# A change to a kernel

A Trainium2 kernel in raw Bass. Each change is traced through the code before it is run; then its result is given, and at the end why.

## The inputs

The reference program's inputs, by name, type and shape:

~~~text
x: float32 [8, 128, 512]
ctx_4096: float32 [8, 128, 512]
mask_BxSxS2_bk0: bool [8, 128, 128]
L0_attn_Wq: float32 [512, 512]
L0_attn_Wk: float32 [128, 512]
L0_attn_Wv: float32 [128, 512]
L0_attn_Wo: float32 [512, 512]
L0_xattn_position_bias: float32 [32, 128, 128]
L0_xattn_ln_weight: float32 [512]
L0_xattn_w_q: float32 [4096, 512]
L0_xattn_w_k: float32 [4096, 512]
L0_xattn_w_v: float32 [4096, 512]
L0_xattn_w_out: float32 [512, 4096]
L0_ffn_W_base: float32 [512, 512]
L0_ffn_b_base: float32 [512]
L0_ffn_lora_A: float32 [16, 8, 512]
L0_ffn_lora_B: float32 [16, 512, 8]
L0_ffn_router_W: float32 [16, 512]
L0_ffn_router_b: float32 [16]
L0_ffn_domain_prior: float32 [16]
L0_ffn_active: int32 [4]
~~~

## The kernel

This version passes the check below. Parts that the changes do not touch are left out, as marked.

~~~python
from contextlib import ExitStack
from dataclasses import dataclass
from typing import Any, Callable
import numpy as np
import concourse.bass as bass
from concourse import mybir
ALU = mybir.AluOpType
ACT = mybir.ActivationFunctionType
AX_X = mybir.AxisListType.X
F32 = mybir.dt.float32
F32R = mybir.dt.float32r
I32 = mybir.dt.int32
U8 = mybir.dt.uint8
P = 128
B, T, D = 8, 128, 512
KC = D // P
# ... lines 17 to 23 left out
HALF = B // 2
# ... lines 25 to 31 left out
PARTS = ((0, 0), (0, 1), (1, 0))
NE = E * RK + E
EXPERT_INPUTS = ("wbase", "war", "wB", "b_base")
def gate(nc, spare):
    nc.vector.memset(spare, 0.0)
class Chain:
    def __init__(self, eng, sem, start):
        self.eng, self.sem, self.start, self.n = eng, sem, start, 0
# ... lines 40 to 62 left out
class Memory:
    def __init__(self, nc, whole):
# ... lines 65 to 70 left out
        self.xnT = split(left, whole, "xnT", [P, KC, B * T])
        self.acc = left(whole, "acc", [P, B, D])
        self.stage = left(whole, "stage", [P, KC * B * T])
        self.ident = left(whole, "ident", [P, P])
        self.spare = left(whole, "spare", [P, 4])
# ... lines 76 to 90 left out
        self.stx, self.mvx, self.rstx = (left(whole, "st_x", [P, B, 6]), left(whole, "mv_x", [P, B, 2]),
                                         left(whole, "rstd_x", [P, B]))
        self.sty, self.mvy, self.rsty = (left(whole, "st_y", [P, B, 6]), left(whole, "mv_y", [P, B, 2]),
                                         left(whole, "rstd_y", [P, B]))
        self.nmry = left(whole, "minus_mean_rstd", [P, B])
        with ExitStack() as first:
# ... lines 97 to 99 left out
            self.wout = split(left, first, "wout1", [P, KC, D])
            self.onT = split(left, first, "onT", [P, KC, T])
            self.y, self.x1, self.xn = (left(first, n, [P, D]) for n in ("y1", "x1", "xn"))
            self.on = left(first, "on", [P, H1, DH1])
            self.lnw = left(first, "lnw", [P, D])
            self.causal = left(first, "causal", [P, T])
            self.v1 = left(first, "v1", [P, 4, G1, DH1 + 1])
            self.wq = split(right, first, "wq1", [P, KC, D])
# ... lines 108 to 110 left out
            self.rot_a, self.rot_b, self.rot = (right(first, n, [P, D + KV1]) for n in ("rot_a", "rot_b", "rot"))
# ... lines 112 to 119 left out
        left(whole, "rest_of_k3T1", [P, D])
        self.at = split(left, whole, "at", [P, 2, HG, HALF * T])
        self.wo = split(left, whole, "wo", [P, HG, D])
        self.o_raw = left(whole, "o_raw", [P, HG, D])
# ... lines 124 to 130 left out
        def sem(name):
            return whole.enter_context(nc.semaphore(name))
# ... lines 133 to 143 left out
def self_attention(nc, a, sem, banks, mem):
    acc, stage, ident, spare, xnT = mem.acc, mem.stage, mem.ident, mem.spare, mem.xnT
# ... lines 146 to 150 left out
    on, onT, y, x1, xn = mem.on, mem.onT, mem.y, mem.x1, mem.xn
    minus_half, eps, mx, nmx, rs, st, mv, cols = (mem.half1, mem.eps1, mem.mx1, mem.nmx1, mem.rs, mem.st, mem.mv,
                                                  mem.cols)
    wq_raw = stage[:, 0:KC * D].rearrange("p (c n) -> p c n", c=KC)
    wkv_raw = stage[:, KC * D:KC * (D + 2 * KV1)].rearrange("p (c n) -> p c n", c=KC)
    wout_raw = acc[:, 0:KC, :]
# ... lines 157 to 175 left out
    s_y, s_bn, s_mv, s_r, s_x1, s_acc = (sem("a_" + n) for n in ("y", "bn", "mean_var", "inverse_roots", "x1", "acc"))
# ... lines 177 to 203 left out
    def gpsimd(pool):
# ... lines 205 to 210 left out
        def xT_lo(b):
            pool.wait_ge(s_xhi, b + 1)
            at_least(pool, s_q, b - 1)
            nc.gpsimd.tensor_tensor(xT[1][:, b % 2], xT_raw[:], f32(xT[0][:, b % 2]), ALU.subtract).then_inc(s_xlo, 1)
        def inverse_roots(b):
            link = Chain(pool, c_pool, 4 * b)
            pool.wait_ge(s_mv, b + 1)
            link.link(nc.gpsimd.tensor_tensor(cols[:, 0:1], mv[:, 1:2], eps[:], ALU.add))
            link.link(nc.gpsimd.tensor_tensor(cols[:, 0:1], cols[:, 0:1], minus_half[:], ALU.pow))
            link.link(nc.gpsimd.tensor_tensor(cols[:, 1:2], cols[:, 0:1], cols[:, 0:1], ALU.mult))
            nc.gpsimd.tensor_tensor(cols[:, 1:2], cols[:, 1:2], mv[:, 1:2], ALU.mult).then_inc(c_pool, 1)
            assert link.n == 3
            pool.wait_ge(c_pool, 4 * b + 4)
            nc.gpsimd.tensor_tensor(cols[:, 2:3], cols[:, 1:2], eps[:], ALU.add).then_inc(s_r, 1)
# ... lines 225 to 230 left out
        def step(t, j):
            if j % 2 == 0 and live(t - 2):
                n = (t - 2) * G1 + j
                pool.wait_ge(s_mx, n + 1)
                nc.gpsimd.tensor_tensor(sm[:, j % 2], sm[:, j % 2],
                                        mx[:, j % 2].rearrange("p (r one) -> p r one", one=1)
                                        .broadcast_to([P, R1, T]), ALU.subtract).then_inc(s_sub, 1)
            if j == 0 and live(t - 4):
                inverse_roots(t - 4)
            if j == (3 if t == 1 else 5) and live(t):
# ... lines 241 to 243 left out
                nc.gpsimd.tensor_tensor(rot[:], rot_a[:], rot_b[:], ALU.add).then_inc(s_rot, 1)
            if j == 7 and live(t):
                pool.wait_ge(s_hi3, t + 1)
                nc.gpsimd.tensor_tensor(q3[:, :, 2 * DH1:3 * DH1],
                                        rot[:, 0:D].rearrange("p (h d) -> p h d", d=DH1),
                                        q3[:, :, 0:DH1], ALU.subtract).then_inc(s_q3lo, 1)
            if j == 3 and live(t - 4):
                b = t - 4
                pool.wait_ge(s_x1, b + 1)
                nc.gpsimd.tensor_tensor(acc[:, b], x1[:], x1[:], ALU.add).then_inc(s_acc, 1)
# ... lines 254 to 258 left out
            if j == 7 and t == 2:
                pool.wait_ge(s_wo1, KC)
                nc.gpsimd.dma_start(acc[:], a["x"]).then_inc(s_res, 16)
                nc.gpsimd.dma_start(stage[:], a["cT"]).then_inc(s_stage, 16)
        return step
    def scalar(act):
# ... lines 265 to 268 left out
        def stack_copy(b, m, nth):
# ... lines 270 to 274 left out
            g = slice(4 * (m - 4), 4 * (m - 4) + 4)
# ... lines 276 to 287 left out
        def step(t, j):
# ... lines 289 to 305 left out
            if j == (6 if late(t) else 2) and live(t - 4):
                b = t - 4
                act.wait_ge(s_xnT, b + 1)
                nc.scalar.copy(xnT[0][:, :, b * T:(b + 1) * T],
# ... lines 310 to 319 left out
            if j == 6 and live(t):
                act.wait_ge(s_rot, t + 1)
                at_least(act, s_t3, 6 * t)
                nc.scalar.copy(k3[:, :, 0, 0:DH1].bitcast(F32R),
                               rot[:, D:D + KV1].rearrange("p (g d) -> p g d", d=DH1)).then_inc(s_khi, 1)
                nc.scalar.copy(q3[:, :, 0:2 * DH1].bitcast(F32R).rearrange("p h (two d) -> p h two d", two=2),
                               rot[:, 0:D].rearrange("p (h one d) -> p h one d", one=1, d=DH1)
                               .broadcast_to([P, H1, 2, DH1])).then_inc(s_hi3, 1)
        return step
    def vector(dve):
        dve.wait_ge(s_whi, 1)
        nc.vector.tensor_tensor(wkv[1][:], wkv_raw, f32(wkv[0][:]), ALU.subtract).then_inc(s_wkv, 1)
        for i in range(2):
            dve.wait_ge(s_whi, 2 + i)
            nc.vector.tensor_tensor(wq[1][:, 2 * i:2 * i + 2], wq_raw[:, 2 * i:2 * i + 2],
                                    f32(wq[0][:, 2 * i:2 * i + 2]), ALU.subtract).then_inc(s_wq, 1)
        dve.wait_ge(s_rope, 16)
        dve.wait_ge(s_fill, 1)
        def turn(ps, lo, n, tab):
# ... lines 339 to 344 left out
            nc.vector.tensor_tensor(ra, src, table(0, 0, DH1), ALU.mult)
            nc.vector.tensor_tensor(rb[:, :, 0:half], src[:, :, half:DH1], table(1, 0, half), ALU.mult)
            return nc.vector.tensor_tensor(rb[:, :, half:DH1], src[:, :, 0:half], table(1, half, DH1), ALU.mult)
        def normalise(b, i):
            o = o_bank[i][:, 0:HB * (DH1 + 1)].rearrange("p (h d) -> p h d", d=DH1 + 1)
            hs = slice(i * HB, (i + 1) * HB)
# ... lines 351 to 353 left out
            nc.vector.tensor_tensor(on[:, hs, :], o[:, :, 0:DH1],
                                    rs[:, hs].rearrange("p (h one) -> p h one", one=1)
                                    .broadcast_to([P, HB, DH1]), ALU.mult).then_inc(s_on, 1)
        def step(t, j):
            if live(t - 2):
# ... lines 359 to 361 left out
                gate(nc, spare[:, j % 2:j % 2 + 1])
                for r in range(R1):
                    ins = nc.vector.tensor_tensor_reduce(
                        sm[:, j % 2, r], SA[:, r * T:(r + 1) * T], causal[:], 1.0, MASKED,
                        ALU.add, ALU.max, mx[:, j % 2, r:r + 1])
                ins.then_inc(s_mx, 1)
                if j % 2 == 1:
                    dve.wait_ge(s_mx, n + 1)
                    nc.vector.tensor_scalar(nmx[:], mx[:, 1], -1.0, None, ALU.mult).then_inc(s_neg, 1)
            if j == 1 and live(t):
                dve.wait_ge(s_kv, t + 1)
                at_least(dve, s_rot, t)
                turn(KVB, D, KV1, 2)
# ... lines 375 to 377 left out
            if j == (2 if late(t) else 1) and live(t - 4):
# ... lines 379 to 381 left out
                nc.vector.tensor_scalar(x1[:], y[:], mv[:, 0:1], cols[:, 0:1], ALU.subtract, ALU.mult)\
                    .then_inc(s_x1, 1)
                dve.wait_ge(s_x1, b + 1)
                nc.vector.scalar_tensor_tensor(out=xn[:], in0=x1[:], scalar=cols[:, 3:4], in1=lnw[:],
                                               op0=ALU.mult, op1=ALU.mult).then_inc(s_xn, 1)
            if j == 3 and live(t - 3):
                normalise(t - 3, 1)
            if j == (7 if late(t) else 3) and live(t - 4):
                b = t - 4
                dve.wait_ge(s_xnhi, b + 1)
                nc.vector.tensor_tensor(xnT[1][:, :, b * T:(b + 1) * T],
                                        KVB[:].rearrange("p (c t) -> p c t", c=KC),
                                        f32(xnT[0][:, :, b * T:(b + 1) * T]), ALU.subtract).then_inc(s_xnlo, 1)
            if j == 4 and live(t):
                dve.wait_ge(s_q, t + 1)
                turn(QB, 0, D, 0).then_inc(s_rq, 1)
# ... lines 398 to 404 left out
            if t == 2:
                for c in WOUT_PIECES.get(j, ()):
                    dve.wait_ge(s_wohi, 1)
                    nc.vector.tensor_tensor(wout[1][:, c], wout_raw[:, c], f32(wout[0][:, c]), ALU.subtract)\
                        .then_inc(s_wo1, 1)
            if j == 5 and live(t - 3):
                b = t - 3
                dve.wait_ge(s_onhi, b + 1)
                nc.vector.tensor_tensor(onT[1][:], KVB[:].rearrange("p (c t) -> p c t", c=KC), f32(onT[0][:]),
                                        ALU.subtract).then_inc(s_onlo, 1)
            if j == 6 and live(t):
                dve.wait_ge(s_khi, t + 1)
                nc.vector.tensor_copy(k3[:, :, 0, 2 * DH1:3 * DH1], k3[:, :, 0, 0:DH1])
                nc.vector.tensor_tensor(k3[:, :, 0, DH1:2 * DH1],
                                        rot[:, D:D + KV1].rearrange("p (g d) -> p g d", d=DH1),
                                        k3[:, :, 0, 0:DH1], ALU.subtract).then_inc(s_k3a, 1)
# ... lines 421 to 424 left out
            if j == 7 and live(t - 3):
# ... lines 426 to 428 left out
                nc.vector.tensor_tensor(y[:], QB[:], acc[:, b], ALU.add).then_inc(s_y, 1)
                dve.wait_ge(s_y, b + 1)
                nc.vector.bn_stats(st[:], y[:]).then_inc(s_bn, 1)
                dve.wait_ge(s_bn, b + 1)
                gate(nc, spare[:, 2:3])
                nc.vector.bn_aggr(mv[:], st[:]).then_inc(s_mv, 1)
        return step
    def tensor(pe, kT_taken):
        def four(bank, blocks):
            for k, blk in enumerate(blocks):
                ins = nc.tensor.transpose(bank[:, k * T:(k + 1) * T], blk, ident[:])
            return ins
        def x_times(b, out, w, lo, n):
            return product(nc, out, [[(xT[p][:, b % 2, c, :], w[q][:, c, lo:lo + n]) for c in range(KC)]
                                     for p, q in PARTS])
# ... lines 444 to 519 left out
        def step(t, j):
# ... lines 521 to 542 left out
            if j == (0 if t == 1 else 2) and 0 < t < B:
                at_least(pe, s_y, t - 3)
                at_least(pe, s_rq, t)
                x_times(t, QB[:, 0:D // 2], wq, 0, D // 2)
            if j == (0 if t == 1 else 3) and 0 < t < B:
                x_times(t, QB[:, D // 2:D], wq, D // 2, D // 2).then_inc(s_q, 1)
# ... lines 549 to 569 left out
            if j == 6 and live(t - 3):
# ... lines 571 to 576 left out
                product(nc, QB[:], [[(onT[p][:, c, :], wout[q][:, c, :]) for c in range(KC)]
                                    for p, q in PARTS]).then_inc(s_wout, 1)
# ... lines 579 to 581 left out
def product(nc, out, parts, start=True):
    pairs = [p for part in parts for p in part]
    for i, (lhs, rhs) in enumerate(pairs):
        ins = nc.tensor.matmul(out, lhs, rhs, start=start and i == 0, stop=i == len(pairs) - 1)
    return ins
def layer(nc, a, sem, banks, mem, prev_a, out_d):
    with ExitStack() as ctx:
        xnT, acc, stage, ident, spare = mem.xnT, mem.acc, mem.stage, mem.ident, mem.spare
        cT, mask8, mask, qk_raw, v_raw, o_raw = mem.cT, mem.mask8, mem.mask, mem.qk_raw, mem.v_raw, mem.o_raw
        wqk, wv, wo, bias, bm, qT, kT, v = mem.wqk, mem.wv, mem.wo, mem.bias, mem.bm, mem.qT, mem.kT, mem.v
        sm, pr, prT, at = mem.sm, mem.pr, mem.prT[:, 0], mem.at
        mx, nmx, sums, rsum = mem.mx, mem.nmx, mem.sums, mem.rsum
        small, active, active_f, hit, prior_eps = mem.small, mem.active, mem.active_f, mem.hit, mem.prior_eps
        router_b, prior, iota = (small[n] for n in ("router_b", "prior", "iota"))
        count, logit0, minus_half, eps = mem.count, mem.logit0, mem.half2, mem.eps2
        logit, nmax, alpha, asum = mem.logit, mem.nmax, mem.alpha, mem.asum
        stx, mvx, rstx, sty, mvy, rsty, nmry = mem.stx, mem.mvx, mem.rstx, mem.sty, mem.mvy, mem.rsty, mem.nmry
        QB, KVB, TA, SA, SB_, PT1, O0, O1 = banks
        S = [SB_, PT1]
        PQ, PK, PT, PO = TA, QB, O1, KVB
        PX = [O0, SA]
        LAST = B + 2
        at0, views = 0, {}
        for name in EXPERT_INPUTS:
            n0 = a[name].shape[1]
            views[name] = stage[:, at0:at0 + n0]
            at0 += n0
        wb_raw = views["wbase"].rearrange("p (c n) -> p c n", c=KC)
        war_raw = views["war"].rearrange("p (c n) -> p c n", c=KC)
        wB, b_base = views["wB"], views["b_base"]
        wb = [cT[i][:, :, 0:D] for i in range(2)]
        war = [cT[i][:, :, D:D + NE] for i in range(2)]
        x2 = qk_raw[0][:].rearrange("p q c j -> p (q c j)").rearrange("p (i d) -> p i d", i=2)
        upool = qk_raw[1][:].rearrange("p q c j -> p (q c j)")
        u = upool[:, 0:2 * P].rearrange("p (i e r) -> p i e r", i=2, r=RK)
        uT = upool[:, 2 * P:4 * P]
        y2 = v_raw[:].rearrange("p c j -> p (c j)").rearrange("p (i d) -> p i d", i=2)
        first_v_raw = qk_raw[1][:].rearrange("p q c j -> p (q c j)").rearrange("p (c j) -> p c j", c=KC)
        first_qk1_raw = qk_raw[0][:]
        PIECES = 4
        def piece(ap, k):
# ... lines 623 to 628 stand in the diff
        e_bnx, e_mvx, e_vex, e_rx = sem("c_bn_x"), sem("c_mean_var_x"), sem("c_var_eps_x"), sem("c_rstd_x")
        e_bny, e_mvy, e_vey, e_pwy, e_ry = (sem("c_" + n) for n in ("bn_y", "mean_var_y", "var_eps_y", "rstd_y", "shift_y"))
        e_x2, e_xb, e_xt, e_xh, e_xl = (sem("c_" + n) for n in ("x2", "x2_bias", "x2_transposed", "x2T_hi", "x2T_lo"))
        e_ar, e_lg, e_e, c_soft, e_u, e_ut, e_uc = (sem("c_" + n) for n in (
            "experts_a", "logits", "alpha_exp", "soft_chain", "u", "u_transposed", "uT"))
        e_base, e_y, e_o, e_st = sem("c_sum"), sem("c_y"), sem("c_o"), sem("c_stored")
        SOFT = 6
        s_mask_in, s_experts_in = sem("b_mask_in"), sem("b_experts_in")
        s_chi, s_clo = sem("b_ctx_hi"), sem("b_ctx_lo")
        s_mask = sem("b_mask")
        s_qk_in = [sem(f"b_qk{i}_in") for i in range(HG)]
        s_v_in, s_o_in, s_bias_in = sem("b_v_in"), sem("b_o_in"), sem("b_bias_in")
        s_wqk_h = [sem(f"b_wqk{i}_hi") for i in range(HG)]
        s_wqk = [sem(f"b_wqk{i}") for i in range(HG)]
        s_wv_h, s_wv = sem("b_wv_hi"), sem("b_wv")
        s_wo_h, s_wo = sem("b_wo_hi"), sem("b_wo")
        s_bm = sem("b_bias_mask")
        s_q, s_k, s_qT, s_kT = sem("b_q"), sem("b_k"), sem("b_qT"), sem("b_kT")
        s_v, s_vc = sem("b_v"), sem("b_v_copied")
        s_s, s_nm, s_e, s_p = sem("b_scores"), sem("b_negmax"), sem("b_exp"), sem("b_probs")
        s_t, s_prT, s_pv = sem("b_probs_transposed"), sem("b_prT"), sem("b_pv")
        s_ah, s_al = sem("b_at_hi"), sem("b_at_lo")
        s_out, s_acc = sem("b_out"), sem("b_acc")
        c_dve = sem("b_dve_chain")
        DVE_CHAIN = 3
        block = ctx.enter_context(nc.Block())
        def one(ap, g):
            return ap[bass.ds(g, 1)]
        def groups(eng, step):
            step(0, True, False)
            with eng.Fori(1, NG - 1) as g:
                step(g, False, False)
            step(NG - 1, False, True)
        def old_out(g, s, first):
            if first:
                return None
            return (B * (g - 1), B * (g - 1) + HALF, B * (g - 1) + HALF, B * g)[s]
        @block.sync
        def _(sp):
            def load_qk(i, g):
                sp.dma_start(qk_raw[i][:], one(a["wqk"], g)[:, :, i].rearrange("g p q c j -> p (g q) c j"))\
                    .then_inc(s_qk_in[i], 16)
            def load_v(g):
# ... lines 672 to 677 left out
            load_qk(0, 0)
            sp.dma_start(first_v_raw, one(a["wv"], 0).rearrange("g p c j -> p (g c) j")).then_inc(s_v_in, 16)
            for n0 in ("router_b", "prior", "iota"):
                sp.dma_start(small[n0][:], a[n0]).then_inc(e_small, 16)
            sp.dma_start(active[:], a["active"].partition_broadcast(P)).then_inc(e_act_in, 16)
            sp.wait_ge(s_wqk[0], 1)
            sp.dma_start(first_qk1_raw, one(a["wqk"], 0)[:, :, 1].rearrange("g p q c j -> p (g q) c j"))\
                .then_inc(s_qk_in[1], 16)
            sp.wait_ge(prev_a.s_s, B * G1)
            sp.dma_start(mask8[:], a["mask"]).then_inc(s_mask_in, 16)
            load_bias(0)
            sp.wait_ge(prev_a.s_xnT, B)
            load_o(0)
            sp.wait_ge(s_clo, PIECES)
            def next_group(g, between=None):
                sp.wait_ge(s_wv, g + 1)
                load_v(g + 1)
                sp.wait_ge(s_wqk[0], g + 1)
                load_qk(0, g + 1)
                sp.wait_ge(s_wqk[1], g + 1)
                load_qk(1, g + 1)
                if between is not None:
                    between()
                sp.wait_ge(s_wo, g + 1)
                load_o(g + 1)
                sp.wait_ge(s_bm, TILES * g + TILES)
                load_bias(g + 1)
            def load_experts():
                at = 0
                for name in EXPERT_INPUTS:
                    n = a[name].shape[1]
                    sp.dma_start(stage[:, at:at + n], a[name]).then_inc(s_experts_in, 16)
                    at += n
            next_group(0, load_experts)
            with sp.Fori(1, NG - 1) as g:
                next_group(g)
            for b in range(B):
                sp.wait_ge(e_o, b + 1)
                sp.dma_start(out_d[b * T:(b + 1) * T, :], acc[:, b]).then_inc(e_st, 16)
            sp.wait_ge(e_st, 16 * B)
        @block.gpsimd
        def _(pool):
            def bias_mask(g, s, first):
                n = TILES * g + s
                if s == 0:
                    pool.wait_ge(s_bias_in, 16 * g + 16)
                if not first or s >= 2:
                    pool.wait_ge(s_nm, n - 1)
                nc.gpsimd.tensor_tensor(bm[:, s % 2], mask[:, HALF * (s // HG):HALF * (s // HG + 1), :],
                                        bias[:, s % HG:s % HG + 1, :].broadcast_to([P, HALF, T]), ALU.add)\
                    .then_inc(s_bm, 1)
            def rstd_x(p):
                pool.wait_ge(e_mvx, 2 * p + 2)
                nc.gpsimd.tensor_tensor(rstx[:, 2 * p:2 * p + 2], mvx[:, 2 * p:2 * p + 2, 1], eps[:], ALU.add)\
                    .then_inc(e_vex, 1)
                pool.wait_ge(e_vex, p + 1)
                nc.gpsimd.tensor_tensor(rstx[:, 2 * p:2 * p + 2], rstx[:, 2 * p:2 * p + 2], minus_half[:], ALU.pow)\
                    .then_inc(e_rx, 1)
            def add_bias(b):
                pool.wait_ge(e_x2, b + 1)
                nc.gpsimd.tensor_tensor(acc[:, b], x2[:, b % 2], b_base, ALU.add).then_inc(e_xb, 1)
            def rstd_y(b):
                pool.wait_ge(e_mvy, b + 1)
                nc.gpsimd.tensor_tensor(rsty[:, b:b + 1], mvy[:, b, 1:2], eps[:, 0:1], ALU.add).then_inc(e_vey, 1)
                pool.wait_ge(e_vey, b + 1)
                nc.gpsimd.tensor_tensor(rsty[:, b:b + 1], rsty[:, b:b + 1], minus_half[:, 0:1], ALU.pow)\
                    .then_inc(e_pwy, 1)
                pool.wait_ge(e_pwy, b + 1)
                nc.gpsimd.tensor_scalar(nmry[:, b:b + 1], mvy[:, b, 0:1], rsty[:, b:b + 1], -1.0, ALU.mult, ALU.mult)\
                    .then_inc(e_ry, 1)
            nc.gpsimd.memset(eps[:], LN_EPS)
            nc.gpsimd.memset(minus_half[:], -0.5).then_inc(e_half, 1)
            pool.wait_ge(e_half, 1)
            step_a = prev_a.gpsimd(pool)
            def hi_c(k):
# ... lines 753 to 803 left out
        def _(act):
# ... lines 805 to 846 left out
            def hi_x2(b):
                act.wait_ge(e_xt, b + 1)
                nc.scalar.copy(xnT[0][:, :, b * T:(b + 1) * T], XT[b % 2][:].rearrange("p (c t) -> p c t", c=KC))\
# ... lines 850 to 853 left out
            def copy_uT(p):
                act.wait_ge(e_ut, p + 1)
                nc.scalar.copy(uT, UT[:, 0:2 * T]).then_inc(e_uc, 1)
            def last_norm(b):
                act.wait_ge(e_ry, b + 1)
                nc.scalar.activation(acc[:, b], y2[:, b % 2], ACT.Identity, bias=nmry[:, b:b + 1],
                                     scale=rsty[:, b:b + 1]).then_inc(e_o, 1)
            def step(g, first, last):
                for s in range(TILES):
# ... lines 863 to 890 left out
                    if s == 1 and last:
                        act.wait_ge(s_experts_in, 16 * len(EXPERT_INPUTS))
                        act.wait_ge(s_k, TILES * NG - 2)
                        for c in range(KC):
                            nc.scalar.copy(wb[0][:, c], wb_raw[:, c]).then_inc(e_wbh, 1)
# ... lines 896 to 907 left out
                            nc.scalar.activation(hit[:, 0:1], mem.half1[:], ACT.Exp).then_inc(e_lp, 1)
                        copy_k(n + 1, s + 1)
                    if not (last and s == TILES - 1):
                        copy_prT(n - 1, False)
                    b = (HALF + 2 * s) % B
                    c = 2 * n + HALF
                    has_v = not (last and s in (1, 3))
                    used = (None if first else TILES * g) if s < 2 else TILES * g + 2
                    if last and s == 2:
                        b, c, used = B - 2, B * NG - 2, TILES * g
                    if has_v:
                        copy_v(c, b, used)
                    at_hi(n - 1, (s - 1) % TILES, old_out(g, s, first))
                    if has_v:
                        copy_v(c + 1, b + 1, used)
                if last:
                    n = TILES * NG
                    copy_prT(n - 1, False)
                    at_hi(n - 1, TILES - 1, B * (NG - 1))
                    for b in range(4):
                        hi_x2(b)
                    exp_alpha(0)
                    exp_alpha(1)
                    copy_uT(0)
                    hi_x2(4)
                    hi_x2(5)
                    copy_uT(1)
                    exp_alpha(2)
                    hi_x2(6)
                    hi_x2(7)
                    last_norm(0)
                    last_norm(1)
                    exp_alpha(3)
                    copy_uT(2)
# ... lines 942 to 948 stand in the diff
                nc.scalar.copy(v[:, b:b + 2, :].rearrange("p b n -> p (b n)"), PQ[:]).then_inc(s_vc, 2)
            step_a = prev_a.scalar(act)
            for t in range(LAST):
                for j in range(G1):
                    step_a(t, j)
                    if t == LAST - 1 and j == 2:
                        copy_q(0, 0)
                    if t == LAST - 1 and j == 4:
                        copy_k(0, 0)
                    if t == LAST - 1 and j == 6:
                        copy_two_v(0)
            step_a(LAST, 0)
            step_a(LAST, 1)
            copy_two_v(2)
            step_a(LAST, 2)
            groups(act, step)
        @block.vector
        def _(dve):
            def lo(parts, raw, s_h, s_done, count):
                dve.wait_ge(s_h, count)
                nc.vector.tensor_tensor(parts[1][:], raw[:], f32(parts[0][:]), ALU.subtract).then_inc(s_done, 1)
            def masked_scores(n, s, first, link):
                dve.wait_ge(s_s, n + 1)
                dve.wait_ge(s_bm, n + 1)
                if not first or s >= 2:
                    dve.wait_ge(s_e, n - 1)
                gate(nc, spare[:, s % 2:s % 2 + 1])
                for k in range(HALF):
                    ins = nc.vector.tensor_tensor_reduce(sm[:, s % 2, k], S[s % 2][:, k * T:(k + 1) * T],
                                                         bm[:, s % 2, k], 1.0, FLOOR, ALU.add, ALU.max,
                                                         mx[:, s % 2, k:k + 1])
                link.link(ins)
                nc.vector.tensor_scalar(nmx[:, s % 2], mx[:, s % 2], -1.0, None, ALU.mult).then_inc(s_nm, 1)
            def normalise(n, s, link):
# ... lines 983 to 985 left out
                nc.vector.tensor_tensor(pr[:, s % 2], pr[:, s % 2],
                                        rsum[:, s % 2].rearrange("p (b one) -> p b one", one=1)
                                        .broadcast_to([P, HALF, T]), ALU.mult).then_inc(s_p, 1)
            def at_lo(n, s):
                dve.wait_ge(s_ah, n + 1)
                nc.vector.tensor_tensor(at[1][:, s // HG, s % HG], PO[:], f32(at[0][:, s // HG, s % HG]),
                                        ALU.subtract).then_inc(s_al, 1)
            def accumulate(n, j, b):
                dve.wait_ge(s_out, 2 * n - HALF + j + 1)
                dve.wait_ge(s_acc, 2 * n - HALF)
                nc.vector.tensor_tensor(acc[:, b], acc[:, b], PX[b % 2][:], ALU.add).then_inc(s_acc, 1)
            def stats_x(b):
                dve.wait_ge(s_acc, B * (NG - 1) + b + 1)
                nc.vector.bn_stats(stx[:, b], acc[:, b]).then_inc(e_bnx, 1)
                dve.wait_ge(e_bnx, b + 1)
                gate(nc, spare[:, 2:3])
                nc.vector.bn_aggr(mvx[:, b], stx[:, b]).then_inc(e_mvx, 1)
            def norm_x(b):
                dve.wait_ge(e_rx, b // 2 + 1)
                if b >= 2:
                    dve.wait_ge(e_xt, b - 1)
                    dve.wait_ge(e_xb, b - 1)
                nc.vector.tensor_scalar(x2[:, b % 2], acc[:, b], mvx[:, b, 0:1], rstx[:, b:b + 1], ALU.subtract,
                                        ALU.mult).then_inc(e_x2, 1)
            def lo_x2(b):
                tok = slice(b * T, (b + 1) * T)
                dve.wait_ge(e_xh, b + 1)
                nc.vector.tensor_tensor(xnT[1][:, :, tok], XT[b % 2][:].rearrange("p (c t) -> p c t", c=KC),
                                        f32(xnT[0][:, :, tok]), ALU.subtract).then_inc(e_xl, 1)
# ... lines 1015 to 1018 left out
            def soft(p):
# ... lines 1020 to 1022 left out
                link.link(nc.vector.tensor_tensor(logit[:], ar[:, :, E * RK:NE], wide(logit0[:], E), ALU.add))
                link.link(nc.vector.tensor_reduce(nmax[:], logit[:], AX_X, ALU.max))
                nc.vector.tensor_tensor(logit[:], logit[:], tall(nmax[:]), ALU.subtract).then_inc(e_lg, 1)
                dve.wait_ge(e_e, p + 1)
                link.link(nc.vector.tensor_tensor(alpha[:], alpha[:], wide(count[:], E), ALU.mult))
                link.link(nc.vector.reduce_sum(asum[:], alpha[:], AX_X))
                link.link(nc.vector.reciprocal(asum[:], asum[:]))
                link.link(nc.vector.scalar_tensor_tensor(out=alpha[:], in0=alpha[:], scalar=SCALING,
                                                         in1=tall(asum[:]), op0=ALU.mult, op1=ALU.mult))
# ... lines 1032 to 1034 left out
                nc.vector.tensor_tensor(u, ar[:, :, 0:E * RK].rearrange("p i (e r) -> p i e r", r=RK),
                                        alpha[:].rearrange("p i (e one) -> p i e one", one=1)
                                        .broadcast_to([P, 2, E, RK]), ALU.mult).then_inc(e_u, 1)
            def sum_y(b):
                dve.wait_ge(e_base, b + 1)
                dve.wait_ge(e_xb, b + 1)
                if b >= 2:
                    dve.wait_ge(e_o, b - 1)
                nc.vector.tensor_tensor(y2[:, b % 2], BASE[b % 3][:], acc[:, b], ALU.add).then_inc(e_y, 1)
                dve.wait_ge(e_y, b + 1)
                nc.vector.bn_stats(sty[:, b], y2[:, b % 2]).then_inc(e_bny, 1)
                dve.wait_ge(e_bny, b + 1)
                gate(nc, spare[:, 3:4])
                nc.vector.bn_aggr(mvy[:, b], sty[:, b]).then_inc(e_mvy, 1)
            def experts_constants():
# ... lines 1050 to 1054 left out
                for k in range(1, EA):
                    pre.link(nc.vector.tensor_scalar(hit[:], iota[:], active_f[:, k:k + 1], None, ALU.is_equal))
                    pre.link(nc.vector.tensor_tensor(count[:], count[:], hit[:], ALU.add))
                pre.link(nc.vector.tensor_tensor(logit0[:], logit0[:], router_b[:], ALU.add))
                pre.link(nc.vector.tensor_scalar(hit[:], count[:], 0.0, MASKED, ALU.is_equal, ALU.mult))
                pre.link(nc.vector.tensor_tensor(logit0[:], logit0[:], hit[:], ALU.add))
            def step(g, first, last):
                for s in range(TILES):
# ... lines 1063 to 1081 left out
                    if s == 3 and last:
                        dve.wait_ge(e_warh, 1)
                        nc.vector.tensor_tensor(war[1], war_raw, f32(war[0]), ALU.subtract).then_inc(e_war, 1)
# ... lines 1085 to 1088 left out
                    if s == 1 and last:
                        for c in range(KC):
                            dve.wait_ge(e_wbh, c + 1)
                            nc.vector.tensor_tensor(wb[1][:, c], wb_raw[:, c], f32(wb[0][:, c]), ALU.subtract)\
# ... lines 1093 to 1101 left out
                    if first and s == 2:
                        dve.wait_ge(e_small, 48)
                        nc.vector.tensor_scalar(prior_eps[:], prior[:], PRIOR_EPS, None, ALU.add).then_inc(e_pe, 1)
                    if first and s == TILES - 1:
                        experts_constants()
                if last:
                    n = TILES * NG
                    at_lo(n - 1, TILES - 1)
                    norm_x(0)
                    norm_x(1)
                    stats_x(2)
                    lo_x2(0)
                    lo_x2(1)
                    stats_x(3)
                    accumulate(n, 0, 4)
                    norm_x(2)
                    norm_x(3)
                    accumulate(n, 1, 5)
                    stats_x(4)
                    stats_x(5)
                    soft(0)
                    accumulate(n, 2, 6)
                    lo_x2(2)
                    lo_x2(3)
                    accumulate(n, 3, 7)
                    norm_x(4)
                    norm_x(5)
                    soft(1)
                    stats_x(6)
                    stats_x(7)
                    lo_x2(4)
                    lo_x2(5)
                    norm_x(6)
                    norm_x(7)
                    sum_y(0)
                    sum_y(1)
                    soft(2)
                    lo_x2(6)
                    lo_x2(7)
# ... lines 1141 to 1148 stand in the diff
                    .then_inc(s_clo, 1)
            def first_lo(parts, raw, s_h, s_done):
                dve.wait_ge(s_h, 1)
                nc.vector.tensor_tensor(parts[1][:], raw, f32(parts[0][:]), ALU.subtract).then_inc(s_done, 1)
            step_a = prev_a.vector(dve)
            for t in range(LAST):
                for j in range(G1):
                    step_a(t, j)
                    if t == LAST - 2 and j == 3:
                        first_lo(wqk[0], qk_raw[0][:], s_wqk_h[0], s_wqk[0])
                    if t == LAST - 2 and j in (5, 7):
                        lo_c((j - 5) // 2)
                    if t == LAST - 1 and j == 0:
                        first_lo(wv, first_v_raw, s_wv_h, s_wv)
                    if t == LAST - 1 and j in (2, 3):
                        lo_c(j)
                    if t == LAST - 1 and j == 5:
                        first_lo(wqk[1], first_qk1_raw, s_wqk_h[1], s_wqk[1])
            step_a(LAST, 1)
            step_a(LAST, 3)
            dve.wait_ge(s_mask_in, 16)
            nc.vector.tensor_scalar(mask[:], mask8[:], -1.0, -MASKED, ALU.add, ALU.mult).then_inc(s_mask, 1)
            groups(dve, step)
        @block.tensor
        def _(pe):
            def project_q(g, m):
                i, half = m % HG, m // HG
                tok = slice(half * HALF * T, (half + 1) * HALF * T)
                pe.wait_ge(s_wqk[i], g + 1)
                product(nc, PQ[:], [[(wqk[i][p][:, 0, c], xnT[q][:, c, tok]) for c in range(KC)] for p, q in PARTS])\
                    .then_inc(s_q, 1)
            def project_k(g, m, bank=PK):
                i, half = m % HG, m // HG
                pe.wait_ge(s_wqk[i], g + 1)
                tok = slice(half * HALF * T, (half + 1) * HALF * T)
                product(nc, bank[:], [[(wqk[i][p][:, 1, c], cT[q][:, c, tok]) for c in range(KC)] for p, q in PARTS])\
                    .then_inc(s_k, 1)
            def project_v(b):
                product(nc, PX[b % 2][:, 0:HG * DH2],
                        [[(cT[p][:, c, b * T:(b + 1) * T], wv[q][:, c, :]) for c in range(KC)] for p, q in PARTS])\
                    .then_inc(s_v, 1)
            def first_project(w, part):
                other, out = ((xnT, PQ), (cT, PK))[w]
                pairs = [(wqk[0][p][:, w, c], other[q][:, c, 0:HALF * T]) for p, q in PARTS for c in range(KC)]
                half = len(pairs) // 2
                for i in range(part * half, (part + 1) * half):
                    ins = nc.tensor.matmul(out[:], *pairs[i], start=i == 0, stop=i == len(pairs) - 1)
                if part == 1:
                    ins.then_inc((s_q, s_k)[w], 1)
            def first_project_v(b):
                product(nc, PQ[:, (b % 2) * HG * DH2:(b % 2 + 1) * HG * DH2],
                        [[(cT[p][:, c, b * T:(b + 1) * T], wv[q][:, c, :]) for c in range(KC)] for p, q in PARTS])\
# ... lines 1201 to 1228 left out
            def scores(n, s, first):
# ... lines 1230 to 1233 left out
                for k in range(HALF):
                    tok = slice(k * T, (k + 1) * T)
# ... lines 1236 to 1253 left out
            def output(b, half, fresh=None):
                tok = slice((b - half * HALF) * T, (b - half * HALF + 1) * T)
                for i in range(HG):
                    for p, q in PARTS:
                        if fresh is not None and i == HG - 1 and (p, q) == PARTS[0]:
# ... lines 1259 to 1261 left out
                        ins = nc.tensor.matmul(PX[b % 2][:], at[p][:, half, i, tok], wo[q][:, i, :],
                                               start=i == 0 and (p, q) == PARTS[0],
                                               stop=i == HG - 1 and (p, q) == PARTS[-1])
                ins.then_inc(s_out, 1)
            def transpose_x2(b):
# ... lines 1267 to 1269 left out
                else:
                    pe.wait_ge(e_xl, b - 1)
                for c in range(KC):
                    ins = nc.tensor.transpose(XT[b % 2][:, c * T:(c + 1) * T], x2[:, b % 2, c * P:(c + 1) * P], ident[:])
                ins.then_inc(e_xt, 1)
            def x2_times(out, b, w, stop):
                pairs = [(xnT[p][:, c, b * T:(b + 1) * T], w[q][:, c, :]) for p, q in PARTS for c in range(KC)]
                for i, (lhs, rhs) in enumerate(pairs):
                    ins = nc.tensor.matmul(out, lhs, rhs, start=i == 0, stop=stop and i == len(pairs) - 1)
                return ins
            def experts_a(p):
                if p == 0:
                    pe.wait_ge(e_war, 1)
                if p < 2:
                    pe.wait_ge(s_nm, TILES * NG - 1 + p)
                else:
                    pe.wait_ge(e_u, p - 1)
                for i in range(2):
                    pe.wait_ge(e_xl, 2 * p + i + 1)
                    ins = x2_times(AR[p % 2][:, i * NE:(i + 1) * NE], 2 * p + i, war, True)
                ins.then_inc(e_ar, 1)
            def base(b):
                if b == 0:
                    pe.wait_ge(e_wb, KC)
                    pe.wait_ge(s_al, TILES * NG)
                elif b < 3:
                    pe.wait_ge(s_acc, B * NG - 2 + b)
                else:
                    pe.wait_ge(e_y, b - 2)
                pe.wait_ge(e_xl, b + 1)
                x2_times(BASE[b % 3][:], b, wb, False)
            def transpose_u(p):
                pe.wait_ge(e_u, p + 1)
                if p == 0:
                    pe.wait_ge(s_prT, TILES * NG)
                else:
                    pe.wait_ge(e_uc, p)
                for i in range(2):
                    ins = nc.tensor.transpose(UT[:, i * T:(i + 1) * T], u[:, i].rearrange("p e r -> p (e r)"), ident[:])
                ins.then_inc(e_ut, 1)
            def experts_b(b):
# ... lines 1311 to 1316 stand in the diff
                    if first and s < 2:
                        first_tiles(s)
                        continue
                    sp = (s - 1) % TILES
                    had_out = not (first and s < 3)
                    scores(n, s, first)
                    if not (last and s == TILES - 1):
                        project_q(g if s < TILES - 1 else g + 1, (s + 1) % TILES)
                        project_k(g if s < TILES - 1 else g + 1, (s + 1) % TILES)
                    transposes(n - 1, sp)
                    v_ready = B * g if s == 0 else B * g + HALF * (sp // HG + 1)
                    def out(j):
                        if j == 0 and s == 2:
                            pe.wait_ge(s_wo, g + 1)
                        output((HALF + 2 * s + j) % B, 0 if s >= 2 else 1, n if j == 0 and s in (0, 2) else None)
                    if last and s in (1, 3):
                        for j in range(2):
                            pe.wait_ge(s_acc, 2 * n - 5 + j)
                            out(j)
                            if j == 0:
                                pv(n - 1, sp, v_ready, False)
                        continue
                    moved = last and s == 2
                    for j in range(2):
                        b = B - 2 + j if moved else (HALF + 2 * s + j) % B
                        pe.wait_ge(s_wv, g + 1 if s < 2 or moved else g + 2)
                        if had_out:
                            pe.wait_ge(s_acc, 2 * n - 5 + j)
                        pe.wait_ge(s_vc, 2 * n + (1 if moved else 3) + j)
                        project_v(b)
                        if j == 0:
                            pv(n - 1, sp, v_ready, False)
                    for j in range(2):
                        pe.wait_ge(s_vc, 2 * n + HALF + j + (-1 if moved else 1))
                        out(j)
                if last:
                    n = TILES * NG
                    transposes(n - 1, TILES - 1)
                    pv(n - 1, TILES - 1, B * NG, False)
                    for j in range(HALF):
                        pe.wait_ge(s_acc, 2 * n - 5 + j)
                        output(HALF + j, 1, n if j == 0 else None)
                        if j == 0:
                            transpose_x2(0)
                            transpose_x2(1)
                        if j == 1:
                            experts_a(0)
                            transpose_x2(2)
                            transpose_x2(3)
                    experts_a(1)
                    base(0)
                    transpose_u(0)
                    transpose_x2(4)
                    transpose_x2(5)
                    base(1)
                    experts_b(0)
                    experts_b(1)
                    transpose_u(1)
                    experts_a(2)
                    base(2)
                    transpose_x2(6)
                    transpose_x2(7)
                    base(3)
                    experts_b(2)
                    experts_b(3)
                    experts_a(3)
                    base(4)
                    transpose_u(2)
                    base(5)
                    experts_b(4)
                    experts_b(5)
# ... lines 1388 to 1395 stand in the diff
                    step_a(t, j)
                    if t < LAST - 1:
                        continue
                    if j == 0:
                        pe.wait_ge(prev_a.s_xnlo, HALF)
                        pe.wait_ge(prev_a.s_q3T, 4 * B)
                        pe.wait_ge(s_wqk[0], 1)
                    if j == 2:
                        pe.wait_ge(prev_a.s_y, B - 2)
                        pe.wait_ge(s_clo, PIECES // 2)
                    if j < 4:
                        first_project(j // 2, j % 2)
                    if j == 4:
                        pe.wait_ge(s_qT, 1)
                        pe.wait_ge(s_wv, 1)
                    if j in (4, 5):
                        first_project_v(j - 4)
                    if j == 7:
                        pe.wait_ge(s_vc, 2)
                        first_project_v(2)
            step_a(LAST, 0)
            first_project_v(3)
            step_a(LAST, 1)
            step_a(LAST, 2)
            groups(pe, step)
def rope_tables():
    f = np.float32
    inv = (1.0 / np.power(f(500000.0), np.arange(0, DH1, 2, dtype=f) / f(DH1))).astype(f)
    wavelen = (f(2.0 * np.pi) / inv).astype(f)
    lo, hi = 1024 / 4.0, 1024 / 1.0
    inv2 = np.where(wavelen > hi, inv / f(32.0), inv).astype(f)
    smooth = ((f(1024) / wavelen - f(1.0)) / f(3.0)).astype(f)
    smoothed = ((f(1.0) - smooth) * inv2 / f(32.0) + smooth * inv2).astype(f)
    medium = ~(wavelen < hi) & ~(wavelen > lo)
# ... lines 1430 to 1436 left out
def kernel(x, ctx_4096, mask_BxSxS2_bk0, L0_attn_Wq, L0_attn_Wk, L0_attn_Wv, L0_attn_Wo, L0_xattn_position_bias,
# ... lines 1438 to 1455 left out
    arrays = {
# ... lines 1457 to 1464 left out
        "wo": wo2.T.reshape(NG, HG, DH2, D).transpose(0, 2, 1, 3),
# ... lines 1466 to 1469 left out
        "war": chunks(np.concatenate([arr(L0_ffn_lora_A).reshape(E * RK, D), arr(L0_ffn_router_W)], axis=0).T)
        .reshape(P, -1),
        "wB": arr(L0_ffn_lora_B).transpose(0, 2, 1).reshape(E * RK, D),
# ... lines 1473 to 1486 left out
    aps["out"] = nc.dram_tensor("out_0", (B, T, D), F32, kind="ExternalOutput").ap()
# ... lines 1488 to 1490 left out
~~~

## The check

Each version is built for the chip and then run in the instruction-level simulator with its race detector on. The run must end, and the outputs must be finite and agree with the reference within bounds. A version can fail by a data race, a semaphore race, a deadlock, NaN or inf, wrong values, a read of memory that it has not written, or a refusal by the build. The simulator fills memory that was never written with NaN and refuses most reads of bytes that still belong to an earlier tile.

## Change 1, to the kernel above

~~~diff
--- before.py
+++ after.py
@@ -623,6 +623,8 @@
             return ap[:, 2 * (k % 2):2 * (k % 2) + 2, k // 2 * HALF * T:(k // 2 + 1) * HALF * T]
         cT_raw = stage[:].rearrange("p (c n) -> p c n", c=KC)
         XT, AR, UT, BASE = [PQ, PK], S, PT, [PO, PX[0], PX[1]]
+        HALVES = [slice(0, D // 2), slice(D // 2, D)]
+        LAST_BASE = [BASE[(B - 1) % 3][:, 0:D // 2], XT[0][:, 0:D // 2]]
         e_small, e_act_in, e_half = sem("c_small_in"), sem("c_active_in"), sem("c_minus_half")
         e_pe, e_lp, c_pre = sem("c_prior_eps"), sem("c_log_prior"), sem("c_pre_chain")
         e_wbh, e_wb, e_warh, e_war = sem("c_wb_hi"), sem("c_wb"), sem("c_war_hi"), sem("c_war")
@@ -942,7 +944,7 @@
                     last_norm(2)
                     last_norm(3)
                     copy_uT(3)
-                    for b in range(4, B):
+                    for b in range(4, B - 1):
                         last_norm(b)
             def copy_two_v(b):
                 act.wait_ge(s_v, b + 2)
@@ -1141,8 +1143,25 @@
                     sum_y(2)
                     sum_y(3)
                     soft(3)
-                    for b in range(4, B):
+                    for b in range(4, B - 1):
                         sum_y(b)
+                    last_sum()
+            def last_sum():
+                b = B - 1
+                dve.wait_ge(e_xb, B)
+                dve.wait_ge(e_o, b - 1)
+                for h in range(2):
+                    dve.wait_ge(e_base, b + 1 + h)
+                    nc.vector.tensor_tensor(y2[:, b % 2, HALVES[h]], LAST_BASE[h], acc[:, b, HALVES[h]], ALU.add)\
+                        .then_inc(e_y, 1)
+                    dve.wait_ge(e_y, b + 1 + h)
+                    nc.vector.bn_stats(stx[:, h], y2[:, b % 2, HALVES[h]]).then_inc(e_bny, 1)
+                dve.wait_ge(e_bny, b + 2)
+                gate(nc, spare[:, 3:4])
+                nc.vector.bn_aggr(mvy[:, b], stx[:, 0:2].rearrange("p h s -> p (h s)")).then_inc(e_mvy, 1)
+                dve.wait_ge(e_pwy, B)
+                nc.vector.tensor_scalar(acc[:, b], y2[:, b % 2], mvy[:, b, 0:1], rsty[:, b:b + 1], ALU.subtract,
+                                        ALU.mult).then_inc(e_o, 1)
             def lo_c(k):
                 dve.wait_ge(s_chi, k + 1)
                 nc.vector.tensor_tensor(piece(cT[1], k), piece(cT_raw, k), f32(piece(cT[0], k)), ALU.subtract)\
@@ -1311,6 +1330,16 @@
                 pe.wait_ge(e_uc, b // 2 + 1)
                 nc.tensor.matmul(BASE[b % 3][:], uT[:, (b % 2) * T:(b % 2 + 1) * T], wB, start=False, stop=True)\
                     .then_inc(e_base, 1)
+            def last_base(h):
+                if h == 0:
+                    pe.wait_ge(e_y, B - 3)
+                    pe.wait_ge(e_xl, B)
+                    pe.wait_ge(e_uc, B // 2)
+                pairs = [(xnT[p][:, c, (B - 1) * T:B * T], wb[q][:, c, HALVES[h]]) for p, q in PARTS for c in range(KC)]
+                for i, (lhs, rhs) in enumerate(pairs):
+                    nc.tensor.matmul(LAST_BASE[h], lhs, rhs, start=i == 0, stop=False)
+                nc.tensor.matmul(LAST_BASE[h], uT[:, ((B - 1) % 2) * T:((B - 1) % 2 + 1) * T], wB[:, HALVES[h]],
+                                 start=False, stop=True).then_inc(e_base, 1)
             def step(g, first, last):
                 for s in range(TILES):
                     n = TILES * g + s
@@ -1388,8 +1417,8 @@
                     transpose_u(3)
                     base(6)
                     experts_b(6)
-                    base(7)
-                    experts_b(7)
+                    for h in range(2):
+                        last_base(h)
             step_a = prev_a.tensor(pe, s_kT)
             for t in range(LAST):
                 for j in range(G1):
~~~

### Trace

1. Hunks in order.
   - Hunk 1 adds `HALVES` (columns 0:256 and 256:512) and `LAST_BASE`. With `BASE = [PO, PX[0], PX[1]]`, index 7 % 3 = 1 gives `PX[0]` = `O0`, and `XT[0]` = `PQ` = `TA`.
   - Hunk 2 shortens ACT's final loop to `range(4, B - 1)`, so ACT no longer runs `last_norm(7)`.
   - Hunk 3 shortens DVE's `sum_y` loop to b = 4..6 and adds `last_sum`, which touches `y2[:, 1]`, `stx[:, 0:2]`, `mvy[:, 7]`, `acc[:, 7]` and semaphores `e_y`, `e_bny`, `e_mvy`, `e_o`.
   - Hunk 4 adds `last_base(h)` on PE, which writes 256 columns of `O0` and then of `TA`, each incrementing `e_base`.
   - Hunk 5 replaces `base(7)` and `experts_b(7)` with the two `last_base` calls.

2. PSUM for half 0. Is `O0` free? Its previous tenant is tile 4 (4 % 3 = 1), read by `sum_y(4)`. The removed `base(7)` waited `e_y >= b - 2` = 5. The new code has `pe.wait_ge(e_y, B - 3)`, also 5, and `sum_y(0..4)` supply exactly those five. DVE's new `e_y` increments come after seven others, so they cannot supply the fifth. The bank is free.

3. PSUM for half 1. Could `TA` still be in use as `XT[0]`? `transpose_x2(6)` filled it, `hi_x2(6)` on ACT copies it, and `lo_x2(6)` on DVE reads it after `e_xh`. The h == 0 branch waits `e_xl >= 8`, which is `lo_x2(7)`, later on DVE than `lo_x2(6)`. Since `lo_x2(6)` waited for the copy, both readers are finished. The wait precedes h = 1 on the same PE queue.

4. Bank conflict between halves. DVE reads half 0 in `O0` while PE writes half 1 in `TA`. These are separate entries of `banks`, and the passing code gives each a full 512-column fp32 output, so they are different 2 KiB banks. The Trainium skill's PSUM page says collisions concern one bank and quadrant; different banks are clean. Each half also opens its own bank with `start=i == 0` and closes with the `uT` product, so neither clears the other's bits.

5. Matmul operands. `xnT` tile 7 needs `e_xl` 8, which is waited. `wb` was covered by `base(0)`'s `pe.wait_ge(e_wb, KC)` earlier on PE. `uT` for pair 3 needs `copy_uT(3)`: `e_uc >= B // 2` = 4, the same value as `experts_b(7)` needed with 7 // 2 + 1. Slices 256 wide of `wb` and `wB` match the 256-wide outputs.

6. `e_base`. Tiles 0..6 give 7; the halves give 8 and 9. `last_sum` waits `b + 1 + h` = 8 then 9. All increments are from PE in order, so each half is complete when read.

7. `y2[:, 1]` reuse. Its previous content is tile 5, read by ACT in `last_norm(5)`. `dve.wait_ge(e_o, b - 1)` asks for 6, supplied by `last_norm(0..5)`. DVE's own `e_o` increment comes later in its program and cannot count here, so this wait is unambiguous.

8. Statistics. `e_y` goes 8, 9 and is waited at 8, 9 before each `bn_stats`. `e_bny` starts at 7, becomes 9, and `b + 2` = 9 is waited. `stx[:, 0:2]` held x statistics of tiles 0 and 1, whose `bn_aggr` raised `e_mvx`, which Pool awaited before the `e_rx` that DVE awaited in `norm_x(0)`; the old reads are over. Twelve contiguous values are two six-value groups of equal count 256. Aggregating two groups gives mean and variance over 512. Nothing in the printed code rules out that operand, and it has the same two-dimensional form as before.

9. Does Pool still produce `rsty[:, 7]`? The Pool calls are in omitted lines, untouched by the diff, and the old ACT `last_norm(7)` needed `e_ry` 8, so `rstd_y(7)` is run. It awaits `e_mvy` 8, now supplied by `last_sum`, and raises `e_pwy` to 8. DVE waits for `B` = 8, so the power result is ready, and `mvy` is ordered through the same chain. Pool's following read of `rsty` for `nmry` is only a second reader. No cycle appears: Pool does not await `e_o` in `rstd_y`.

10. `acc[:, 7]`. `e_xb >= 8` guarantees the bias sum from Pool, and the last write follows DVE's own two reads, whose completion is certified by the `e_y` waits. (x − mean)·rstd equals the old `scale`/`bias` form in value.

11. `e_o` now has two incrementing engines. ACT supplies seven, for tiles 0..6; DVE supplies one, for tile 7. SP runs `sp.wait_ge(e_o, b + 1)` and then stores `acc[:, b]`. For b = 6 the wait is 7. Can seven be reached without `last_norm(6)`?
    - Before its increment, DVE knows only `e_o >= 6`, meaning tiles 0..5.
    - Its other waits are `e_xb`, `e_base` 8 and 9, `e_y`, `e_bny` and `e_pwy` 8. PE's chain uses `e_y`, `e_xl`, `e_uc`; `copy_uT(3)` precedes `last_norm(4)` on ACT, so it proves nothing about tile 6.
    - Pool's `rstd_y(6)` raises `e_ry` to 7, which releases ACT's `last_norm(6)`; Pool then goes on to `rstd_y(7)`, whose `e_pwy` releases DVE. No printed wait brings ACT's completion back.
    So `last_norm(6)` on ACT and the last `tensor_scalar` on DVE are unordered. With 6 on the counter, either one makes it 7.

12. Consequence. If DVE gets there first, SP passes the wait for tile 6 and the DMA reads `acc[:, 6]` while ACT is still to write it. In the likely timing ACT comes first, because tile 7 still has two sums, statistics and a Pool round trip ahead. The overview page of the Trainium skill says engines run independently and synchronise only through semaphores, so timing orders nothing. The wait for b = 7 needs all eight and is sound; waits 1..6 are met by ACT alone, since DVE increments only after seeing 6.

13. Weighing. Data movement, PSUM reuse and counts hold. The one fault is that `sp.wait_ge(e_o, 7)` can be met by either of two unordered increments, from ACT or from DVE. This stands in the dependency structure whatever the timing, while the possible data race on `acc[:, 6]` and stale values follow from it. The forecast is a semaphore race on `e_o`.

Verdict before the run: it fails with a semaphore race (chance of passing: 8 in 100).

### Result

The version failed with a semaphore race.

~~~text
SemaphoreRace: DVE (I-3160) increments semaphore 190:c_o from 7 to 8 and is not ordered after SP (I-155)'s wait for it >= 7, which can be met by Activation (I-1638) (incremented it to 7) and also by this update: on hardware the wait may pass after either.
~~~

## Trying a fix

Step 11 found this fault. Semaphore 190, `c_o`, is `e_o`; SP's wait for 7 can be met by ACT's `last_norm(6)` or by DVE's final `tensor_scalar`, which reported 7 to 8. DVE must observe ACT's seventh increment before raising its own; its wait for 6 can stay early.

~~~diff
--- before.py
+++ after.py
@@ -1161,4 +1161,5 @@
                 nc.vector.bn_aggr(mvy[:, b], stx[:, 0:2].rearrange("p h s -> p (h s)")).then_inc(e_mvy, 1)
                 dve.wait_ge(e_pwy, B)
+                dve.wait_ge(e_o, B - 1)
                 nc.vector.tensor_scalar(acc[:, b], y2[:, b % 2], mvy[:, b, 0:1], rsty[:, b:b + 1], ALU.subtract,
                                         ALU.mult).then_inc(e_o, 1)
~~~

Only ACT can supply the first seven increments, so DVE's eighth is ordered after those that SP's wait for 7 counts. ACT's `last_norm(6)` needs `e_ry` 7, raised from the statistics of `sum_y(6)`, earlier on DVE, so no cycle should arise. The remaining risk is a hidden fault, chiefly the two-group `bn_aggr` operand or a left-out wait. Both look unlikely, so a pass is expected. Chance of passing: 92 in 100.

The patched version passed the check.

The run confirms that `dve.wait_ge(e_o, B - 1)` cures the reported race; the patched version was not run on a chip. It adds more order than the data need: the last `tensor_scalar` reads nothing that `last_norm(6)` writes, so their overlap is given up. A semaphore of its own for tile 7 would keep it. The forecast's absence of a cycle rested partly on left-out Pool calls.

## Why change 1 failed

For a wait for at least a count, an increment that it did not count is safe when it is ordered after the wait, or after the increments that the wait counted. The message states the first half; the pass agrees with the second, a rule of the checker. Before change 1, all eight `e_o` increments came from ACT's `last_norm`, in order.

The result on a chip could be wrong: engines synchronise only through semaphores, by the Trainium skill's overview, so with DVE first SP could store `acc[:, 6]` before ACT wrote it. That order is not run and unlikely in timing, since DVE must first await Pool's `e_pwy` of 8.

The trace in hindsight. Step 11 decided it, after checking that DVE's waits, PE's chain and Pool's `e_pwy` bring back nothing about `last_norm(6)`. Step 9 rests on left-out Pool calls to `rstd_y`; the pass makes it likely that they stand as inferred. Step 12's `acc[:, 6]` hazard is the consequence, not a separate fault, and the patched version lacks it because SP's wait for 7 can be met by ACT alone. The pass supports the counts in steps 6 to 8, and the two-group `bn_aggr` operand, in the simulator.

To carry over. When a change gives a counted semaphore an increment from another engine, check each wait for a lower count: the new increment must be ordered after that wait, or after the increments that the wait counts. Otherwise give it its own semaphore.
